# A change to a kernel

A Trainium2 kernel in Tile for eight cores. Each change is traced through the code before it is run; then its result is given, and at the end why.

## The inputs

From the reference program:

~~~python
kernel_name = 'mk_flamingo_gated_d1_seqx_r4_7792cc'
~~~

The reference program's inputs, by name, type and shape, before any split over the cores:

~~~text
x: bfloat16 [16, 128, 1024]
ctx_4096: bfloat16 [16, 128, 1024]
g_xattn: bfloat16 [1]
g_ffn: bfloat16 [1]
L0_xattn_Wq: bfloat16 [1024, 1024]
L0_xattn_Wk: bfloat16 [1024, 256]
L0_xattn_Wv: bfloat16 [1024, 256]
L0_xattn_Wo: bfloat16 [1024, 1024]
L0_ffn_W_gate: bfloat16 [2752, 1024]
L0_ffn_W_up: bfloat16 [2752, 1024]
L0_ffn_W_down: bfloat16 [1024, 2752]
~~~

## The kernel

This version passes the check below.

~~~python
from concourse import bass, mybir
from concourse.libnrt import (
    PhysicalAddress,
    get_dma_mask_from_physical,
    logical_to_physical_core_id,
)
BF = mybir.dt.bfloat16
F32 = mybir.dt.float32
AF = mybir.ActivationFunctionType
ALU = mybir.AluOpType
AX = mybir.AxisListType
ET = mybir.EngineType
GROUPS = [list(range(8))]
ALL8 = ("core_a", "core_b", "hbm")
PIECES = [768, 768, 640, 576]
PIECE_P = [128, 128, 128, 96]
N_ARMS = 512
EPS = 1e-5
def input_shard_spec():
    return {
        "x": (ALL8, None, None),
        "ctx_4096": (ALL8, None, None),
        "L0_ffn_W_gate": (None, ALL8),
        "L0_ffn_W_up": (None, ALL8),
        "L0_ffn_W_down": (ALL8, None),
    }
def kernel(tc, ins, outs):
    nc = tc.nc
    x, ctx = ins["x"], ins["ctx_4096"]
    wq, wk, wv, wo = (ins["L0_xattn_W" + c] for c in "qkvo")
    wg, wu, wd = (ins["L0_ffn_W_" + c] for c in ("gate", "up", "down"))
    out = outs[0]
    with (
        tc.sbuf_pool(name="big", bufs=1) as big,
        tc.sbuf_pool(name="small", bufs=1) as small,
        tc.sbuf_pool(name="rot", bufs=2) as rot,
    ):
        body(tc, nc, big, small, rot, x, ctx, wq, wk, wv, wo, wg, wu, wd,
             ins["g_xattn"], ins["g_ffn"], out)
def body(tc, nc, big, small, rot, x, ctx, wq, wk, wv, wo, wg, wu, wd, g1, g2, out):
    pe, dve, act, pool, sp = nc.tensor, nc.vector, nc.scalar, nc.gpsimd, nc.sync
    def at(shape, off, name, dt=BF):
        return big.tile(shape, dt, name=name, offset=off)
    OW = [0, 24576, 49152, 69632]
    ctx_s = at([128, 2, 1024], 69632, "ctx_s")
    ctxT = at([128, 8, 256], 73728, "ctxT")
    xn = at([128, 2, 1024], 77824, "xn")
    xnT = at([128, 8, 256], 81920, "xnT")
    wk_s = at([128, 8, 256], 88064, "wk_s")
    wv_s = at([128, 8, 256], 92160, "wv_s")
    wq_r = at([128, 8, 1024], 49152, "wq_r")
    wq_s = at([128, 8, 2, 4, 4, 32], 96256, "wq_s")
    wo_s = at([128, 8, 1024], 112640, "wo_s")
    on = 135168
    ngu = []
    for i, w in enumerate(PIECES):
        r = w // PIECE_P[i]
        ngu.append(at([PIECE_P[i], 2, r, 128], on, f"ngu{i}"))
        on += 2 * r * 256
    nd = at([128, 2752], 146944, "nd")
    os_ = 152448
    sgu = []
    for i, w in enumerate(PIECES):
        sgu.append(at([128, 2, w], os_, f"sgu{i}"))
        os_ += 4 * w
    sd = [at([128, 11, 128], 163456 + i * 2816, f"sd{i}") for i in range(2)]
    x_s = at([128, 2, 1024], 169088, "x_s")
    qT = at([128, 2, 2, 4, 128], 173184, "qT")
    kT = at([128, 2, 256], 177280, "kT")
    V = at([128, 2, 8, 34], 178304, "V")
    x1 = at([128, 2, 1024], 187648, "x1", F32)
    gb = small.tile([128, 2], BF, name="gb")
    act.dma_start(out=gb[:, 0:1], in_=g1[None, :].to_broadcast([128, 1]))
    act.dma_start(out=gb[:, 1:2], in_=g2[None, :].to_broadcast([128, 1]))
    for b in range(2):
        sp.dma_start(out=ctx_s[:, b, :], in_=ctx[b])
        act.dma_start(out=x_s[:, b, :], in_=x[b])
    sp.dma_start(out=wk_s[:], in_=wk[:, :].rearrange("(k p) n -> p k n", p=128))
    sp.dma_start(out=wv_s[:], in_=wv[:, :].rearrange("(k p) n -> p k n", p=128))
    wqv = wq[:, :].rearrange("(k p) n -> p k n", p=128)
    for i in range(2):
        sp.dma_start(out=wq_r[:, :, i * 512:(i + 1) * 512], in_=wqv[:, :, i * 512:(i + 1) * 512])
    f0 = 0
    for i, w in enumerate(PIECES):
        for j, src in enumerate((wg, wu)):
            sp.dma_start(
                out=ngu[i][:, j, :, :],
                in_=src[f0:f0 + w, :].rearrange("(p r) d -> p r d", p=PIECE_P[i]),
            )
        f0 += w
    sp.dma_start(out=wo_s[:], in_=wo[:, :].rearrange("(k p) n -> p k n", p=128))
    sp.dma_start(out=nd[:], in_=wd[:, :])
    ident = small.tile([128, 128], BF, name="ident")
    pool.memset(ident[:], 0.0)
    pool.affine_select(out=ident[:], in_=ident[:], compare_op=ALU.not_equal, fill=1.0,
                       base=0, pattern=[[-1, 128]], channel_multiplier=1)
    sel = small.tile([128, 4, 128], BF, name="sel")
    dve.memset(sel[:], 0.0)
    for g in range(4):
        dve.tensor_copy(
            out=sel[:, g, :].rearrange("p (a c) -> p a c", a=1),
            in_=ident[:, g:g + 1].rearrange("p (a c) -> p a c", a=1).to_broadcast([128, 1, 128]),
        )
        for h in range(1, 4):
            dve.tensor_tensor(
                out=sel[:, g, :], in0=sel[:, g, :],
                in1=ident[:, 32 * h + g:32 * h + g + 1].to_broadcast([128, 128]), op=ALU.add)
    eps = small.tile([128, 1], F32, name="eps")
    dve.memset(eps[:], EPS)
    dve.memset(V[:, :, :, 32:33], 1.0)
    tg = small.tile([128, 2], F32, name="tg")
    act.activation(out=tg[:], in_=gb[:], func=AF.Tanh)
    act.preload_act_table_set("natural_log_exp_and_others")
    mbuf = [small.tile([128, 4, 32], BF, name=f"mbuf{u}") for u in range(4)]
    for u in range(4):
        pool.memset(mbuf[u][:], 0.0)
    def norm(src, dst, b, tag):
        st = rot.tile([128, 2, 6], F32, name="st" + tag)
        for i in range(2):
            dve.bn_stats(out=st[:, i, :], in_=src[:, b, i * 512:(i + 1) * 512])
        mv = rot.tile([128, 2], F32, name="mv" + tag)
        dve.bn_aggr(out=mv[:], in_=st[:].rearrange("p a c -> p (a c)"))
        rs = rot.tile([128, 1], F32, name="rs" + tag)
        act.activation(out=rs[:], in_=mv[:, 1:2], func=AF.Ln, bias=eps[:])
        act.activation(out=rs[:], in_=rs[:], func=AF.Exp, scale=-0.5)
        dve.tensor_scalar(out=dst[:, b, :], in0=src[:, b, :], scalar1=mv[:, 0:1],
                          scalar2=rs[:], op0=ALU.subtract, op1=ALU.mult)
    with tc.psum_pool(name="pp", bufs=4) as pp:
        def pt(shape, dt=F32):
            return pp.tile(shape, dt, name="p")
        def transposed(src, dst, b, copy):
            t = pt([128, 8, 128], BF)
            for k in range(8):
                pe.transpose(t[:, k, :], src[:, b, k * 128:(k + 1) * 128], ident[:])
            copy(out=dst[:, :, b * 128:(b + 1) * 128], in_=t[:])
        for b in range(2):
            transposed(ctx_s, ctxT, b, act.copy)
        for b in range(2):
            norm(x_s, xn, b, "a")
        for hq in range(2):
            t = pt([128, 256])
            for k in range(8):
                pe.matmul(t[:], lhsT=wk_s[:, k, hq * 128:(hq + 1) * 128], rhs=ctxT[:, k, :],
                          start=k == 0, stop=k == 7)
            act.copy(out=kT[:, hq, :], in_=t[:])
        for b in range(2):
            t = pt([128, 256])
            for k in range(8):
                pe.matmul(t[:], lhsT=ctxT[:, k, b * 128:(b + 1) * 128], rhs=wv_s[:, k, :],
                          start=k == 0, stop=k == 7)
            act.copy(out=V[:, b, :, 0:32], in_=t[:].rearrange("p (h d) -> p h d", d=32))
        for b in range(2):
            transposed(xn, xnT, b, dve.tensor_copy)
        for hq in range(2):
            src = wq_r[:, :, hq * 512:(hq + 1) * 512].rearrange(
                "p k (h g d) -> p k h g d", h=4, g=4)
            for g in range(4):
                (dve if g < 3 else pool).tensor_copy(
                    out=wq_s[:, :, hq, g, :, :], in_=src[:, :, :, g, :])
        for hq in range(2):
            for g2_ in range(2):
                t = pt([128, 2, 256])
                for gi in range(2):
                    g = g2_ * 2 + gi
                    for k in range(8):
                        w = wq_s[:, k, hq, g, :, :]
                        pe.matmul(t[:, gi, :], lhsT=w.rearrange("p h d -> p (h d)"), rhs=xnT[:, k, :], start=k == 0, stop=k == 7)
                for b in range(2):
                    (act.copy if b else dve.tensor_copy)(
                        out=qT[:, hq, b, g2_ * 2:g2_ * 2 + 2, :], in_=t[:, :, b * 128:(b + 1) * 128])
        WGU = []
        WD = []
        def spread_gu(i):
            w, P = PIECES[i], PIECE_P[i]
            r = w // P
            for j in range(2):
                t = pt([128, r, P], BF)
                for q in range(r):
                    pe.transpose(t[:, q, :], ngu[i][:, j, q, :], ident[:P, :P])
                o = sgu[i][:, j, :].rearrange("d (p r) -> d r p", r=r)
                (act.copy if j else dve.tensor_copy)(out=o, in_=t[:])
            d = at([128, 8, 2, w], OW[i], f"WGU{i}")
            WGU.append(d)
            dv = d[:].rearrange("p r j w -> p r (j w)")
            with tc.collective(replica_groups=GROUPS, shared_outs=[dv], sems=1) as cc:
                inc = cc.remote_dma_broadcast_einops(
                    dv, sgu[i][:].rearrange("p j w -> p (j w)"),
                    remote_sem=cc.sems[0], repeat="R p c -> S p R c")
                cc.wait_inc(cc.sems[0], inc, acquire=[dv])
        def spread_d(i):
            for lo, n in ((0, 6), (6, 5)):
                t = pt([128, n, 128], BF)
                for q in range(n):
                    j = i * 11 + lo + q
                    c = j * 128 if j < 21 else 2624
                    pe.transpose(t[:, q, :], nd[:, c:c + 128], ident[:])
                (dve.tensor_copy if lo else act.copy)(out=sd[i][:, lo:lo + n, :], in_=t[:])
        def send_d(i):
            d = at([128, 8, 11, 128], (88064, 112640)[i], f"WD{i}")
            WD.append(d)
            dv = d[:].rearrange("p r j w -> p r (j w)")
            with tc.collective(replica_groups=GROUPS, shared_outs=[dv], sems=1) as cc:
                inc = cc.remote_dma_broadcast_einops(
                    dv, sd[i][:].rearrange("p j w -> p (j w)"),
                    remote_sem=cc.sems[0], repeat="R p c -> S p R c")
                cc.wait_inc(cc.sems[0], inc, acquire=[dv])
        for i in range(4):
            spread_gu(i)
        for i in range(2):
            spread_d(i)
        attn = at([128, 2, 1024], 135168, "attn")
        attnT = at([128, 8, 256], 139264, "attnT")
        x2n = at([128, 2, 1024], 143360, "x2n")
        x2nT = at([128, 8, 256], 147456, "x2nT")
        with tc.psum_pool(name="ps", bufs=1) as ps:
            for b in range(2):
                for hq in range(2):
                    u = b * 2 + hq
                    s = ps.tile([128, 4, 512], F32, name="s")
                    for g in range(4):
                        for h in range(4):
                            pr = slice(32 * h, 32 * h + 32)
                            pe.matmul(s[:, h, g * 128:(g + 1) * 128], lhsT=qT[pr, hq, b, g, :],
                                      rhs=kT[pr, hq, b * 128:(b + 1) * 128],
                                      start=True, stop=True, tile_position=(32 * h, 0))
                    dve.tensor_reduce(out=mbuf[u][:, :, 0:4],
                                      in_=s[:].rearrange("p h (g k) -> p h g k", g=4),
                                      axis=AX.X, op=ALU.max, negate=True)
                    mt = pt([128, 128], BF)
                    pe.transpose(mt[:], mbuf[u][:].rearrange("p a c -> p (a c)"), ident[:])
                    mT = rot.tile([128, 128], BF, name="mT")
                    act.copy(out=mT[:], in_=mt[:])
                    st_ = ps.tile([128, 4, 512], F32, name="s")
                    for h in range(4):
                        pr = slice(32 * h, 32 * h + 32)
                        pe.matmul(st_[:, h, :], lhsT=kT[pr, hq, b * 128:(b + 1) * 128],
                                  rhs=qT[pr, hq, b, :, :].rearrange("p g q -> p (g q)"),
                                  start=True, stop=False, tile_position=(32 * h, 0))
                    for g in range(4):
                        for h in range(4):
                            pr = slice(32 * h, 32 * h + 32)
                            pe.matmul(st_[:, h, g * 128:(g + 1) * 128], lhsT=sel[pr, g, :],
                                      rhs=mT[pr, :], start=False, stop=g == 3,
                                      tile_position=(32 * h, 0))
                    P = at([128, 4, 4, 128], 179392 + 4096 * (u % 2), f"P{u}")
                    act.activation(out=P[:].rearrange("p h g q -> p h (g q)"), in_=st_[:],
                                   func=AF.Exp, scale=32.0 ** -0.5)
                    for hh in range(2):
                        o = pt([128, 8, 33])
                        for e in range(8):
                            h, g = hh * 2 + e // 4, e % 4
                            pe.matmul(o[:, e, :], lhsT=P[:, h, g, :], rhs=V[:, b, hq * 4 + h, 0:33],
                                      start=True, stop=True)
                        rc = rot.tile([128, 8], F32, name="rc")
                        dve.reciprocal(out=rc[:], in_=o[:, :, 32])
                        c0 = hq * 512 + hh * 256
                        dve.tensor_tensor(
                            out=attn[:, b, c0:c0 + 256].rearrange("p (e d) -> p e d", d=32),
                            in0=o[:, :, 0:32], in1=rc[:].unsqueeze(2).to_broadcast([128, 8, 32]),
                            op=ALU.mult)
                transposed(attn, attnT, b, act.copy)
                for hf in range(2):
                    t = pt([128, 512])
                    for k in range(8):
                        pe.matmul(t[:], lhsT=attnT[:, k, b * 128:(b + 1) * 128],
                                  rhs=wo_s[:, k, hf * 512:(hf + 1) * 512], start=k == 0, stop=k == 7)
                    sl = slice(hf * 512, (hf + 1) * 512)
                    dve.scalar_tensor_tensor(out=x1[:, b, sl], in0=t[:], scalar=tg[:, 0:1],
                                             in1=x_s[:, b, sl], op0=ALU.mult, op1=ALU.add)
                norm(x1, x2n, b, "b")
                transposed(x2n, x2nT, b, dve.tensor_copy)
        for i in range(2):
            send_d(i)
        act.preload_act_table(AF.Silu)
        hT = at([128, 22, 256], 173184, "hT")
        WH = small.tile([128, 8, 128], BF, name="WH")
        for gu in range(2):
            pool.tensor_copy(out=WH[:, :, gu * 64:(gu + 1) * 64], in_=WGU[3][:, :, gu, 512:576])
        pool.memset(hT[0:64, 21, :], 0.0)
        for i in range(4):
            for q in range(PIECES[i] // 128):
                j = 6 * i + q if i < 3 else 17 + q
                t = pt([128, 2, 256])
                for gu in range(2):
                    for k in range(8):
                        pe.matmul(t[:, gu, :], lhsT=WGU[i][:, k, gu, q * 128:(q + 1) * 128],
                                  rhs=x2nT[:, k, :], start=k == 0, stop=k == 7)
                gs = rot.tile([128, 256], BF, name="gs", bufs=3)
                act.activation(out=gs[:], in_=t[:, 0, :], func=AF.Silu)
                dve.tensor_tensor(out=hT[:, j, :], in0=gs[:], in1=t[:, 1, :], op=ALU.mult)
        t = pt([128, 256])
        for k in range(8):
            pe.matmul(t[:], lhsT=WH[:, k, :], rhs=x2nT[:, k, :], start=k == 0, stop=k == 7)
        gs = rot.tile([128, 256], BF, name="gs", bufs=3)
        act.activation(out=gs[64:128, :], in_=t[0:64, :], func=AF.Silu)
        dve.tensor_tensor(out=hT[64:128, 21, :], in0=gs[64:128, :], in1=t[64:128, :], op=ALU.mult)
        outv = out[:, :, :].rearrange("(r b) p d -> b p r d", b=2)
        rv = [at([128, 8, 512], 8192 * pc, f"rv{pc}") for pc in range(4)]
        with (
            tc.psum_pool(name="pd", bufs=4) as pd,
            tc.collective(replica_groups=GROUPS, shared_outs=[r[:] for r in rv], sems=4) as cc,
        ):
            for b in range(2):
                for hf in range(2):
                    pc = b * 2 + hf
                    t = pd.tile([128, 512], F32, name="y")
                    for j in range(22):
                        pe.matmul(t[:], lhsT=hT[:, j, b * 128:(b + 1) * 128],
                                  rhs=WD[j // 11][:, 4 * hf:4 * hf + 4, j % 11, :],
                                  start=j == 0, stop=j == 21)
                    y = at([128, 512], 169088 + 1024 * pc, f"y{pc}")
                    dve.scalar_tensor_tensor(out=y[:], in0=t[:], scalar=tg[:, 1:2],
                                             in1=x1[:, b, hf * 512:(hf + 1) * 512],
                                             op0=ALU.mult, op1=ALU.add)
                    gather(tc, nc, cc, cc.sems[pc], y, rv[pc], outv[b][:, :, hf * 512:(hf + 1) * 512])
def gather(tc, nc, cc, sem, y, rv, ov):
    for arm in tc.SwitchCoreId([ET.Pool, ET.SP], n=N_ARMS):
        rank = arm.logical % 8
        me = int(arm) % 128
        to = logical_to_physical_core_id(arm.logical - rank, arm.node_id_4, trn_type="TRN2")
        if rank == 0:
            cc.wait_entry_barrier(synchronizes=[rv[:]])
            nc.sync.dma_start(out=ov[:, 0, :], in_=y[:])
            cc.wait_inc(sem, 7 * 4, acquire=[rv[:]])
            nc.sync.dma_start(out=ov[:, 1:8, :], in_=rv[:, 1:8, :])
        else:
            mask = get_dma_mask_from_physical(me, to)
            lanes = [e for e in range(16) if mask >> e & 1][:4]
            pa = PhysicalAddress.from_phys(to)
            cc.remote_dma(rv[:, rank, :], y[:], remote_sem=sem, pid=pa.pnc, routing_id=pa.rid,
                          dma_engine_mask=sum(1 << e for e in lanes))
~~~

## The check

Each version is built for the chip and then run in the instruction-level simulator with its race detector on. The run must end, and the outputs must be finite and agree with the reference within bounds. A version can fail by a data race, a semaphore race, a deadlock, NaN or inf, wrong values, a read of memory that it has not written, or a refusal by the build. The simulator fills memory that was never written with NaN and refuses most reads of bytes that still belong to an earlier tile. Tile gives a tile its slot at its first write; tiles of one tag take their slots in the order in which the code first writes them, while other ready work may be reordered; a deadlock over slots is found when the kernel is built.

## Change 1, to the kernel above

~~~diff
--- before.py
+++ after.py
@@ -16,6 +16,7 @@
 PIECE_P = [128, 128, 128, 96]
 N_ARMS = 512
 EPS = 1e-5
+LAST = [(0, 0, 512), (0, 512, 512), (1, 0, 512), (1, 512, 256), (1, 768, 256)]
 def input_shard_spec():
     return {
         "x": (ALL8, None, None),
@@ -69,51 +70,47 @@
     kT = at([128, 2, 256], 177280, "kT")
     V = at([128, 2, 8, 34], 178304, "V")
     x1 = at([128, 2, 1024], 187648, "x1", F32)
+    act.preload_act_table_set("natural_log_exp_and_others")
     gb = small.tile([128, 2], BF, name="gb")
     act.dma_start(out=gb[:, 0:1], in_=g1[None, :].to_broadcast([128, 1]))
     act.dma_start(out=gb[:, 1:2], in_=g2[None, :].to_broadcast([128, 1]))
     for b in range(2):
         sp.dma_start(out=ctx_s[:, b, :], in_=ctx[b])
-        act.dma_start(out=x_s[:, b, :], in_=x[b])
     sp.dma_start(out=wk_s[:], in_=wk[:, :].rearrange("(k p) n -> p k n", p=128))
+    for b in range(2):
+        sp.dma_start(out=x_s[:, b, :], in_=x[b])
     sp.dma_start(out=wv_s[:], in_=wv[:, :].rearrange("(k p) n -> p k n", p=128))
     wqv = wq[:, :].rearrange("(k p) n -> p k n", p=128)
     for i in range(2):
         sp.dma_start(out=wq_r[:, :, i * 512:(i + 1) * 512], in_=wqv[:, :, i * 512:(i + 1) * 512])
-    f0 = 0
-    for i, w in enumerate(PIECES):
+    def load_share(i):
+        f0, w = sum(PIECES[:i]), PIECES[i]
         for j, src in enumerate((wg, wu)):
             sp.dma_start(
                 out=ngu[i][:, j, :, :],
                 in_=src[f0:f0 + w, :].rearrange("(p r) d -> p r d", p=PIECE_P[i]),
             )
-        f0 += w
+    load_share(0)
+    load_share(1)
     sp.dma_start(out=wo_s[:], in_=wo[:, :].rearrange("(k p) n -> p k n", p=128))
+    load_share(2)
+    load_share(3)
     sp.dma_start(out=nd[:], in_=wd[:, :])
     ident = small.tile([128, 128], BF, name="ident")
     pool.memset(ident[:], 0.0)
     pool.affine_select(out=ident[:], in_=ident[:], compare_op=ALU.not_equal, fill=1.0,
                        base=0, pattern=[[-1, 128]], channel_multiplier=1)
     sel = small.tile([128, 4, 128], BF, name="sel")
-    dve.memset(sel[:], 0.0)
-    for g in range(4):
-        dve.tensor_copy(
-            out=sel[:, g, :].rearrange("p (a c) -> p a c", a=1),
-            in_=ident[:, g:g + 1].rearrange("p (a c) -> p a c", a=1).to_broadcast([128, 1, 128]),
-        )
-        for h in range(1, 4):
-            dve.tensor_tensor(
-                out=sel[:, g, :], in0=sel[:, g, :],
-                in1=ident[:, 32 * h + g:32 * h + g + 1].to_broadcast([128, 128]), op=ALU.add)
+    sel1 = small.tile([128, 4], F32, name="sel1")
+    dve.tensor_reduce(out=sel1[:], in_=ident[:].rearrange("p (h r) -> p r h", h=4)[:, 0:4, :],
+                      axis=AX.X, op=ALU.add)
+    dve.tensor_copy(out=sel[:], in_=sel1[:].unsqueeze(2).to_broadcast([128, 4, 128]))
     eps = small.tile([128, 1], F32, name="eps")
     dve.memset(eps[:], EPS)
     dve.memset(V[:, :, :, 32:33], 1.0)
-    tg = small.tile([128, 2], F32, name="tg")
-    act.activation(out=tg[:], in_=gb[:], func=AF.Tanh)
-    act.preload_act_table_set("natural_log_exp_and_others")
-    mbuf = [small.tile([128, 4, 32], BF, name=f"mbuf{u}") for u in range(4)]
-    for u in range(4):
-        pool.memset(mbuf[u][:], 0.0)
+    mbuf = [small.tile([128, 4, 32], BF, name=f"mbuf{u}") for u in range(8)]
+    for u in range(8):
+        (pool if u > 1 else dve).memset(mbuf[u][:], 0.0)
     def norm(src, dst, b, tag):
         st = rot.tile([128, 2, 6], F32, name="st" + tag)
         for i in range(2):
@@ -125,18 +122,23 @@
         act.activation(out=rs[:], in_=rs[:], func=AF.Exp, scale=-0.5)
         dve.tensor_scalar(out=dst[:, b, :], in0=src[:, b, :], scalar1=mv[:, 0:1],
                           scalar2=rs[:], op0=ALU.subtract, op1=ALU.mult)
+    def transposed(pl, src, dst, b, copy):
+        t = pl.tile([128, 8, 128], BF, name="p")
+        for k in range(8):
+            pe.transpose(t[:, k, :], src[:, b, k * 128:(k + 1) * 128], ident[:])
+        copy(out=dst[:, :, b * 128:(b + 1) * 128], in_=t[:])
+    attn = at([128, 2, 1024], 199936, "attn")
+    attnT = at([128, 8, 256], 92160, "attnT")
+    x2n = at([128, 2, 1024], 88064, "x2n")
+    x2nT = at([128, 8, 256], 195840, "x2nT")
+    tg = small.tile([128, 2], F32, name="tg")
+    WGU = [at([128, 8, 2, w], OW[i], f"WGU{i}") for i, w in enumerate(PIECES)]
+    WD = [at([128, 8, 11, 128], (88064, 112640)[i], f"WD{i}") for i in range(2)]
     with tc.psum_pool(name="pp", bufs=4) as pp:
         def pt(shape, dt=F32):
             return pp.tile(shape, dt, name="p")
-        def transposed(src, dst, b, copy):
-            t = pt([128, 8, 128], BF)
-            for k in range(8):
-                pe.transpose(t[:, k, :], src[:, b, k * 128:(k + 1) * 128], ident[:])
-            copy(out=dst[:, :, b * 128:(b + 1) * 128], in_=t[:])
-        for b in range(2):
-            transposed(ctx_s, ctxT, b, act.copy)
-        for b in range(2):
-            norm(x_s, xn, b, "a")
+        for b in range(2):
+            transposed(pp, ctx_s, ctxT, b, act.copy)
         for hq in range(2):
             t = pt([128, 256])
             for k in range(8):
@@ -144,32 +146,38 @@
                           start=k == 0, stop=k == 7)
             act.copy(out=kT[:, hq, :], in_=t[:])
         for b in range(2):
+            norm(x_s, xn, b, "a")
+        for b in range(2):
             t = pt([128, 256])
             for k in range(8):
                 pe.matmul(t[:], lhsT=ctxT[:, k, b * 128:(b + 1) * 128], rhs=wv_s[:, k, :],
                           start=k == 0, stop=k == 7)
             act.copy(out=V[:, b, :, 0:32], in_=t[:].rearrange("p (h d) -> p h d", d=32))
         for b in range(2):
-            transposed(xn, xnT, b, dve.tensor_copy)
-        for hq in range(2):
+            transposed(pp, xn, xnT, b, dve.tensor_copy)
+        gf = small.tile([128, 2], F32, name="gf")
+        dve.tensor_scalar(out=gf[:], in0=gb[:], scalar1=20.0, scalar2=-20.0, op0=ALU.min, op1=ALU.max)
+        act.activation(out=gf[:], in_=gf[:], func=AF.Exp, scale=2.0)
+        dve.tensor_scalar(out=gf[:], in0=gf[:], scalar1=1.0, scalar2=None, op0=ALU.add)
+        dve.reciprocal(out=gf[:], in_=gf[:])
+        dve.tensor_scalar(out=tg[:], in0=gf[:], scalar1=-2.0, scalar2=1.0, op0=ALU.mult, op1=ALU.add)
+        def q_proj(hq):
             src = wq_r[:, :, hq * 512:(hq + 1) * 512].rearrange(
                 "p k (h g d) -> p k h g d", h=4, g=4)
             for g in range(4):
                 (dve if g < 3 else pool).tensor_copy(
                     out=wq_s[:, :, hq, g, :, :], in_=src[:, :, :, g, :])
-        for hq in range(2):
             for g2_ in range(2):
                 t = pt([128, 2, 256])
                 for gi in range(2):
                     g = g2_ * 2 + gi
                     for k in range(8):
-                        w = wq_s[:, k, hq, g, :, :]
-                        pe.matmul(t[:, gi, :], lhsT=w.rearrange("p h d -> p (h d)"), rhs=xnT[:, k, :], start=k == 0, stop=k == 7)
+                        pe.matmul(t[:, gi, :],
+                                  lhsT=wq_s[:, k, hq, g, :, :].rearrange("p h d -> p (h d)"),
+                                  rhs=xnT[:, k, :], start=k == 0, stop=k == 7)
                 for b in range(2):
                     (act.copy if b else dve.tensor_copy)(
                         out=qT[:, hq, b, g2_ * 2:g2_ * 2 + 2, :], in_=t[:, :, b * 128:(b + 1) * 128])
-        WGU = []
-        WD = []
         def spread_gu(i):
             w, P = PIECES[i], PIECE_P[i]
             r = w // P
@@ -179,14 +187,6 @@
                     pe.transpose(t[:, q, :], ngu[i][:, j, q, :], ident[:P, :P])
                 o = sgu[i][:, j, :].rearrange("d (p r) -> d r p", r=r)
                 (act.copy if j else dve.tensor_copy)(out=o, in_=t[:])
-            d = at([128, 8, 2, w], OW[i], f"WGU{i}")
-            WGU.append(d)
-            dv = d[:].rearrange("p r j w -> p r (j w)")
-            with tc.collective(replica_groups=GROUPS, shared_outs=[dv], sems=1) as cc:
-                inc = cc.remote_dma_broadcast_einops(
-                    dv, sgu[i][:].rearrange("p j w -> p (j w)"),
-                    remote_sem=cc.sems[0], repeat="R p c -> S p R c")
-                cc.wait_inc(cc.sems[0], inc, acquire=[dv])
         def spread_d(i):
             for lo, n in ((0, 6), (6, 5)):
                 t = pt([128, n, 128], BF)
@@ -195,70 +195,62 @@
                     c = j * 128 if j < 21 else 2624
                     pe.transpose(t[:, q, :], nd[:, c:c + 128], ident[:])
                 (dve.tensor_copy if lo else act.copy)(out=sd[i][:, lo:lo + n, :], in_=t[:])
-        def send_d(i):
-            d = at([128, 8, 11, 128], (88064, 112640)[i], f"WD{i}")
-            WD.append(d)
-            dv = d[:].rearrange("p r j w -> p r (j w)")
-            with tc.collective(replica_groups=GROUPS, shared_outs=[dv], sems=1) as cc:
-                inc = cc.remote_dma_broadcast_einops(
-                    dv, sd[i][:].rearrange("p j w -> p (j w)"),
-                    remote_sem=cc.sems[0], repeat="R p c -> S p R c")
-                cc.wait_inc(cc.sems[0], inc, acquire=[dv])
-        for i in range(4):
-            spread_gu(i)
-        for i in range(2):
-            spread_d(i)
-        attn = at([128, 2, 1024], 135168, "attn")
-        attnT = at([128, 8, 256], 139264, "attnT")
-        x2n = at([128, 2, 1024], 143360, "x2n")
-        x2nT = at([128, 8, 256], 147456, "x2nT")
-        with tc.psum_pool(name="ps", bufs=1) as ps:
-            for b in range(2):
-                for hq in range(2):
-                    u = b * 2 + hq
-                    s = ps.tile([128, 4, 512], F32, name="s")
-                    for g in range(4):
-                        for h in range(4):
-                            pr = slice(32 * h, 32 * h + 32)
-                            pe.matmul(s[:, h, g * 128:(g + 1) * 128], lhsT=qT[pr, hq, b, g, :],
-                                      rhs=kT[pr, hq, b * 128:(b + 1) * 128],
-                                      start=True, stop=True, tile_position=(32 * h, 0))
-                    dve.tensor_reduce(out=mbuf[u][:, :, 0:4],
-                                      in_=s[:].rearrange("p h (g k) -> p h g k", g=4),
-                                      axis=AX.X, op=ALU.max, negate=True)
-                    mt = pt([128, 128], BF)
-                    pe.transpose(mt[:], mbuf[u][:].rearrange("p a c -> p (a c)"), ident[:])
-                    mT = rot.tile([128, 128], BF, name="mT")
-                    act.copy(out=mT[:], in_=mt[:])
-                    st_ = ps.tile([128, 4, 512], F32, name="s")
-                    for h in range(4):
+        def send(pairs):
+            views = [(d[:].rearrange("p r j w -> p r (j w)"), s_[:].rearrange("p j w -> p (j w)"))
+                     for d, s_ in pairs]
+            with tc.collective(replica_groups=GROUPS, shared_outs=[d for d, _ in views],
+                               sems=len(views)) as cc:
+                incs = [cc.remote_dma_broadcast_einops(d, s_, remote_sem=cc.sems[n],
+                                                       repeat="R p c -> S p R c")
+                        for n, (d, s_) in enumerate(views)]
+                for n, (d, _) in enumerate(views):
+                    cc.wait_inc(cc.sems[n], incs[n], acquire=[d])
+        with tc.psum_pool(name="ps", bufs=2) as ps:
+            def unit(b, hq, p):
+                u = (hq * 2 + b) * 2 + p
+                s = ps.tile([128, 2, 512], F32, name="s")
+                hs = [2 * p, 2 * p + 1]
+                for g in range(4):
+                    for i, h in enumerate(hs):
                         pr = slice(32 * h, 32 * h + 32)
-                        pe.matmul(st_[:, h, :], lhsT=kT[pr, hq, b * 128:(b + 1) * 128],
-                                  rhs=qT[pr, hq, b, :, :].rearrange("p g q -> p (g q)"),
-                                  start=True, stop=False, tile_position=(32 * h, 0))
-                    for g in range(4):
-                        for h in range(4):
-                            pr = slice(32 * h, 32 * h + 32)
-                            pe.matmul(st_[:, h, g * 128:(g + 1) * 128], lhsT=sel[pr, g, :],
-                                      rhs=mT[pr, :], start=False, stop=g == 3,
-                                      tile_position=(32 * h, 0))
-                    P = at([128, 4, 4, 128], 179392 + 4096 * (u % 2), f"P{u}")
-                    act.activation(out=P[:].rearrange("p h g q -> p h (g q)"), in_=st_[:],
-                                   func=AF.Exp, scale=32.0 ** -0.5)
-                    for hh in range(2):
-                        o = pt([128, 8, 33])
-                        for e in range(8):
-                            h, g = hh * 2 + e // 4, e % 4
-                            pe.matmul(o[:, e, :], lhsT=P[:, h, g, :], rhs=V[:, b, hq * 4 + h, 0:33],
-                                      start=True, stop=True)
-                        rc = rot.tile([128, 8], F32, name="rc")
-                        dve.reciprocal(out=rc[:], in_=o[:, :, 32])
-                        c0 = hq * 512 + hh * 256
-                        dve.tensor_tensor(
-                            out=attn[:, b, c0:c0 + 256].rearrange("p (e d) -> p e d", d=32),
-                            in0=o[:, :, 0:32], in1=rc[:].unsqueeze(2).to_broadcast([128, 8, 32]),
-                            op=ALU.mult)
-                transposed(attn, attnT, b, act.copy)
+                        pe.matmul(s[:, i, g * 128:(g + 1) * 128], lhsT=qT[pr, hq, b, g, :],
+                                  rhs=kT[pr, hq, b * 128:(b + 1) * 128],
+                                  start=True, stop=True, tile_position=(32 * h, 0))
+                dve.tensor_reduce(out=mbuf[u][:, hs[0]:hs[0] + 2, 0:4],
+                                  in_=s[:].rearrange("p h (g k) -> p h g k", g=4),
+                                  axis=AX.X, op=ALU.max, negate=True)
+                mt = pt([128, 128], BF)
+                pe.transpose(mt[:], mbuf[u][:].rearrange("p a c -> p (a c)"), ident[:])
+                mT = rot.tile([128, 128], BF, name="mT")
+                act.copy(out=mT[:], in_=mt[:])
+                st_ = ps.tile([128, 2, 512], F32, name="s")
+                for i, h in enumerate(hs):
+                    pr = slice(32 * h, 32 * h + 32)
+                    pe.matmul(st_[:, i, :], lhsT=kT[pr, hq, b * 128:(b + 1) * 128],
+                              rhs=qT[pr, hq, b, :, :].rearrange("p g q -> p (g q)"),
+                              start=True, stop=False, tile_position=(32 * h, 0))
+                for g in range(4):
+                    for i, h in enumerate(hs):
+                        pr = slice(32 * h, 32 * h + 32)
+                        pe.matmul(st_[:, i, g * 128:(g + 1) * 128], lhsT=sel[pr, g, :],
+                                  rhs=mT[pr, :], start=False, stop=g == 3,
+                                  tile_position=(32 * h, 0))
+                P = at([128, 2, 4, 128], 179392 + 2048 * (u % 4), f"P{u}")
+                act.activation(out=P[:].rearrange("p h g q -> p h (g q)"), in_=st_[:],
+                               func=AF.Exp, scale=32.0 ** -0.5)
+                o = pt([128, 8, 33])
+                for e in range(8):
+                    pe.matmul(o[:, e, :], lhsT=P[:, e // 4, e % 4, :],
+                              rhs=V[:, b, hq * 4 + hs[e // 4], 0:33], start=True, stop=True)
+                rc = rot.tile([128, 8], F32, name="rc")
+                dve.reciprocal(out=rc[:], in_=o[:, :, 32])
+                c0 = hq * 512 + p * 256
+                dve.tensor_tensor(
+                    out=attn[:, b, c0:c0 + 256].rearrange("p (e d) -> p e d", d=32),
+                    in0=o[:, :, 0:32], in1=rc[:].unsqueeze(2).to_broadcast([128, 8, 32]),
+                    op=ALU.mult)
+            def out_proj(b):
+                transposed(pp, attn, attnT, b, act.copy)
                 for hf in range(2):
                     t = pt([128, 512])
                     for k in range(8):
@@ -268,64 +260,93 @@
                     dve.scalar_tensor_tensor(out=x1[:, b, sl], in0=t[:], scalar=tg[:, 0:1],
                                              in1=x_s[:, b, sl], op0=ALU.mult, op1=ALU.add)
                 norm(x1, x2n, b, "b")
-                transposed(x2n, x2nT, b, dve.tensor_copy)
-        for i in range(2):
-            send_d(i)
-        act.preload_act_table(AF.Silu)
-        hT = at([128, 22, 256], 173184, "hT")
+                transposed(pp, x2n, x2nT, b, dve.tensor_copy)
+            q_proj(0)
+            unit(0, 0, 0)
+            unit(0, 0, 1)
+            q_proj(1)
+            unit(1, 0, 0)
+            unit(1, 0, 1)
+            spread_gu(0)
+            spread_gu(1)
+            send([(WGU[0], sgu[0]), (WGU[1], sgu[1])])
+            unit(0, 1, 0)
+            unit(0, 1, 1)
+            out_proj(0)
+            unit(1, 1, 0)
+            unit(1, 1, 1)
+            spread_gu(2)
+            spread_gu(3)
+            send([(WGU[2], sgu[2]), (WGU[3], sgu[3])])
+            spread_d(0)
+            spread_d(1)
+            out_proj(1)
+            send([(WD[0], sd[0]), (WD[1], sd[1])])
+    act.preload_act_table(AF.Silu)
+    hT = at([128, 22, 256], 173184, "hT")
+    dve.memset(hT[0:64, 21, :], 0.0)
+    with tc.psum_pool(name="pf", bufs=4) as pf, tc.psum_pool(name="pd", bufs=4) as pd:
+        def gate_up(t, i, q, cols):
+            for gu in range(2):
+                for k in range(8):
+                    pe.matmul(t[:, gu, cols], lhsT=WGU[i][:, k, gu, q * 128:(q + 1) * 128],
+                              rhs=x2nT[:, k, cols], start=k == 0, stop=k == 7)
+        def swish(t, j):
+            gs = rot.tile([128, 256], BF, name="gs", bufs=3)
+            act.activation(out=gs[:], in_=t[:, 0, :], func=AF.Silu)
+            dve.tensor_tensor(out=hT[:, j, :], in0=gs[:], in1=t[:, 1, :], op=ALU.mult)
+        first = [pf.tile([128, 2, 256], F32, name="f") for _ in range(4)]
+        for b in range(2):
+            for q in range(4):
+                gate_up(first[q], 0, q, slice(b * 128, (b + 1) * 128))
+        for q in range(4):
+            swish(first[q], q)
+        for i in range(4):
+            for q in range(4 if i == 0 else 0, PIECES[i] // 128):
+                t = pf.tile([128, 2, 256], F32, name="f")
+                gate_up(t, i, q, slice(0, 256))
+                swish(t, 6 * i + q if i < 3 else 17 + q)
         WH = small.tile([128, 8, 128], BF, name="WH")
         for gu in range(2):
-            pool.tensor_copy(out=WH[:, :, gu * 64:(gu + 1) * 64], in_=WGU[3][:, :, gu, 512:576])
-        pool.memset(hT[0:64, 21, :], 0.0)
-        for i in range(4):
-            for q in range(PIECES[i] // 128):
-                j = 6 * i + q if i < 3 else 17 + q
-                t = pt([128, 2, 256])
-                for gu in range(2):
-                    for k in range(8):
-                        pe.matmul(t[:, gu, :], lhsT=WGU[i][:, k, gu, q * 128:(q + 1) * 128],
-                                  rhs=x2nT[:, k, :], start=k == 0, stop=k == 7)
-                gs = rot.tile([128, 256], BF, name="gs", bufs=3)
-                act.activation(out=gs[:], in_=t[:, 0, :], func=AF.Silu)
-                dve.tensor_tensor(out=hT[:, j, :], in0=gs[:], in1=t[:, 1, :], op=ALU.mult)
-        t = pt([128, 256])
+            dve.tensor_copy(out=WH[:, :, gu * 64:(gu + 1) * 64], in_=WGU[3][:, :, gu, 512:576])
+        t = pf.tile([128, 256], F32, name="f")
         for k in range(8):
             pe.matmul(t[:], lhsT=WH[:, k, :], rhs=x2nT[:, k, :], start=k == 0, stop=k == 7)
         gs = rot.tile([128, 256], BF, name="gs", bufs=3)
         act.activation(out=gs[64:128, :], in_=t[0:64, :], func=AF.Silu)
         dve.tensor_tensor(out=hT[64:128, 21, :], in0=gs[64:128, :], in1=t[64:128, :], op=ALU.mult)
         outv = out[:, :, :].rearrange("(r b) p d -> b p r d", b=2)
-        rv = [at([128, 8, 512], 8192 * pc, f"rv{pc}") for pc in range(4)]
-        with (
-            tc.psum_pool(name="pd", bufs=4) as pd,
-            tc.collective(replica_groups=GROUPS, shared_outs=[r[:] for r in rv], sems=4) as cc,
-        ):
-            for b in range(2):
-                for hf in range(2):
-                    pc = b * 2 + hf
-                    t = pd.tile([128, 512], F32, name="y")
-                    for j in range(22):
-                        pe.matmul(t[:], lhsT=hT[:, j, b * 128:(b + 1) * 128],
-                                  rhs=WD[j // 11][:, 4 * hf:4 * hf + 4, j % 11, :],
-                                  start=j == 0, stop=j == 21)
-                    y = at([128, 512], 169088 + 1024 * pc, f"y{pc}")
-                    dve.scalar_tensor_tensor(out=y[:], in0=t[:], scalar=tg[:, 1:2],
-                                             in1=x1[:, b, hf * 512:(hf + 1) * 512],
-                                             op0=ALU.mult, op1=ALU.add)
-                    gather(tc, nc, cc, cc.sems[pc], y, rv[pc], outv[b][:, :, hf * 512:(hf + 1) * 512])
+        off, rv, ys = 0, [], []
+        for n, (b, c0, w) in enumerate(LAST):
+            rv.append(at([128, 8, w], 16 * off, f"rv{n}"))
+            ys.append(at([128, w], 169088 + 2 * off, f"y{n}"))
+            off += w
+        with tc.collective(replica_groups=GROUPS, shared_outs=[r[:] for r in rv],
+                           sems=len(LAST)) as cc:
+            for n, (b, c0, w) in enumerate(LAST):
+                t = pd.tile([128, w], F32, name="y")
+                for j in range(22):
+                    pe.matmul(t[:], lhsT=hT[:, j, b * 128:(b + 1) * 128],
+                              rhs=WD[j // 11][:, c0 // 128:(c0 + w) // 128, j % 11, :],
+                              start=j == 0, stop=j == 21)
+                dve.scalar_tensor_tensor(out=ys[n][:], in0=t[:], scalar=tg[:, 1:2],
+                                         in1=x1[:, b, c0:c0 + w], op0=ALU.mult, op1=ALU.add)
+                gather(tc, nc, cc, cc.sems[n], ys[n], rv[n], outv[b][:, :, c0:c0 + w])
+def lanes(arm, rank):
+    base = arm.logical - arm.logical % 8
+    src, to = (logical_to_physical_core_id(base + r, arm.node_id_4, trn_type="TRN2")
+               for r in (rank, 0))
+    return PhysicalAddress.from_phys(to), get_dma_mask_from_physical(src, to)
 def gather(tc, nc, cc, sem, y, rv, ov):
     for arm in tc.SwitchCoreId([ET.Pool, ET.SP], n=N_ARMS):
         rank = arm.logical % 8
-        me = int(arm) % 128
-        to = logical_to_physical_core_id(arm.logical - rank, arm.node_id_4, trn_type="TRN2")
         if rank == 0:
             cc.wait_entry_barrier(synchronizes=[rv[:]])
             nc.sync.dma_start(out=ov[:, 0, :], in_=y[:])
-            cc.wait_inc(sem, 7 * 4, acquire=[rv[:]])
+            total = sum(lanes(arm, r)[1].bit_count() for r in range(1, 8))
+            cc.wait_inc(sem, total, acquire=[rv[:]])
             nc.sync.dma_start(out=ov[:, 1:8, :], in_=rv[:, 1:8, :])
         else:
-            mask = get_dma_mask_from_physical(me, to)
-            lanes = [e for e in range(16) if mask >> e & 1][:4]
-            pa = PhysicalAddress.from_phys(to)
+            pa, mask = lanes(arm, rank)
             cc.remote_dma(rv[:, rank, :], y[:], remote_sem=sem, pid=pa.pnc, routing_id=pa.rid,
-                          dma_engine_mask=sum(1 << e for e in lanes))
+                          dma_engine_mask=mask)
~~~

### Trace

1. Hunks in order.
- `LAST`: five output pieces, widths 512, 512, 512, 256, 256.
- Table preload moved to the top; the `x_s` loads moved to the sync queue; share loads interleaved with `wo_s`.
- `sel` is built through the new `sel1` [128,4] F32; `mbuf` grows from 4 to 8 tiles; the Tanh is removed.
- `transposed` takes a pool. `attn`, `attnT`, `x2n`, `x2nT` get new offsets; `WGU`, `WD` are made early.
- `gf` computes tanh through Exp; projections become `q_proj(hq)`.
- Sends are paired, with two semaphores per collective.
- `ps` goes to bufs=2 with two-bank tiles; attention is split into 8 `unit` calls; `P` is halved.
- The FFN uses pools `pf` and `pd`, four `first` tiles with column halves; `WH` copies and the `hT` memset move to Vector.
- The final gather has five pieces and semaphores; `lanes` gives the full mask and `total`.

2. Does `sel` hold the same values? `ident` as "p (h r) -> p r h", rows 0:4, reduced over h gives `sel1[p, r] = sum_h ident[p, 32h+r]`: 1 when p mod 32 = r, else 0. p=0 gives r=0; p=37 gives r=5, so zeros; p=99 gives r=3. The old loop added the same four columns. The sum is in F32, then broadcast to bf16, exact for 0 and 1.

3. Is `tg` still tanh? Clamp to ±20, exp(2g), +1, reciprocal, times -2, +1: 1 - 2/(e^{2g}+1) = tanh g. The largest value is e^40, finite in F32. `gb` is filled by two DMAs into both columns before the read. `tg` is first written by the last `tensor_scalar`, and first read in `out_proj(0)`, later in the code.

4. Map of fixed offsets, end bytes in brackets: WGU0 0 [24576], WGU1 [49152], WGU2 [69632], WGU3 [88064], WD0 88064 [110592], WD1 112640 [135168], ngu [146944], nd [152448], sgu [163456], sd [169088], x_s [173184], qT [177280], kT [178304], V [179392], P [187584], x1 187648 [195840], x2nT 195840 [199936], attn 199936 [204032]. The last two are new ground and meet no other fixed tile.

5. Does it fit? Small pool at 32-byte padding: gb 32, ident 256, sel 1024, sel1 32, eps 32, mbuf 8·256 = 2048, tg 32, gf 32, WH 2048: 5536. Rot: statistics (64+32+32)·2·2 = 512, mT 512, rc 64, gs 3·512 = 1536: 2624. The sum is 204032 + 5536 + 2624 = 212192. The Trainium skill gives about 208 KiB usable per partition after the descriptor scratch, about 212,800 bytes. About 600 bytes remain; an unseen reserve by the builder is the only threat.

6. Do overlapping tiles hand over in first-write order?
- `x2n` (88064) lies on `wk_s`, read last in the kT products; `attnT` (92160) lies on `wv_s`, read last for V. Both are first written in `out_proj(0)`.
- WGU2 covers `wq_r`, read last by the copies in `q_proj(1)`. WGU3 covers `ctx_s`, `ctxT`, `xn`, `xnT`; the last reader is the q products of `q_proj(1)`. The send of these comes after `unit(1,1,1)`.
- WD0 covers `wk_s`, `x2n`, `attnT`, `wq_s`; WD1 covers `wo_s`. All are read last in `out_proj(1)`, and `send([(WD[0]...` follows it.
- Making WGU and WD early does not claim bytes, since the slot comes with the first write. No tile needs bytes whose last reader comes later in the code, so no cycle over slots appears.

7. `P` offsets: unit order gives u = 0,1,2,3,4,5,6,7, so 179392 + 2048·(u%4). u=4 reuses P0's bytes after the products of unit 0. P7 ends at 187584, below x1. `hT` (173184 to 184448) covers qT, kT, V and P tiles, with first write `dve.memset(hT[0:64, 21, :]` after all units. The `ys` end at 173184, over `x_s`, which `out_proj(1)` read last.

8. PSUM banks. pp takes 4, ps takes 2 slots · 2 banks = 4: eight. Later pf 4 + pd 4 = 8, after the first pair of pools closes. The fifth y tile takes slot 0 after the first `scalar_tensor_tensor` has read it.

9. Could two row tiles write one bank together? In unit p=0, h=0 writes bank 0 of the slot and h=1 writes bank 1; p=1 uses rows 64 and 96. Within one tile each bank sees one row tile. A slot passes on only after Vector (`s`) or Scalar (`st_`) has read it, which puts the earlier matmuls before the later ones.

10. Written bits. In `st_`, `start=True` covers all 512 columns of the bank, then four `start=False` adds go to disjoint column quarters: each adds once. In `first`, q=0, b=0 finishes both gu groups over cols 0:128; b=1 then starts at 128:256 and clears the bits of the bank, not the data. No earlier group is still open, so nothing is lost, and all 2·256 columns are written before `swish`.

11. `mbuf[u]`: all eight zeroed in full, then `[:, hs[0]:hs[0]+2, 0:4]` is written. For p=1 this fills heads 2 and 3, whose transposed rows 64..67 and 96..99 are what `mT[pr, :]` and `sel[pr, g, :]` pick. The output of `unit` goes to c0 = hq·512 + p·256; V index hq·4 + hs[e//4]. For e=0 at p=1, h=2, g=0: column hq·512+256, matching the old hh=1. `attn` row b is full before `out_proj(b)`: units (b,0,0), (b,0,1), (b,1,0), (b,1,1) all precede it. V columns 0:33 are all written; column 33 is not read.

12. Does Pool get stuck in a collective while something needs it? Pool's wq_s copies and memsets come before the first send; WH and hT are now on Vector. The order of sends is the same on all cores. In each send both broadcasts are issued before either wait, with separate `cc.sems[n]`, so one payload's increments cannot satisfy the other's wait. The inner workings of the entry barrier are left out of the print.

13. FFN indices: i=0 q 0..3 from `first`, then 4,5; i=1 gives 6..11, i=2 12..16, i=3 17..20; hT 21 holds 64 zero rows plus 64 from WH. 22 slots are filled. The 22nd down block starts at 2624, so its first 64 rows are duplicates met by zeros.

14. Last products: c0//128 gives WD blocks 0:4, 4:8, 0:4, 4:6, 6:8, with widths 512,512,512,256,256, matching `t`. rv offsets 0, 8192, 16384, 24576, 28672, end 32768, over WGU0 and part of WGU1, both read before by the gate and up products; peers are held by the collective's shared outputs.

15. Is the new count right? Before, each sender used 4 lanes and the wait was 7·4, so one increment per lane. Now the sender's mask is `lanes(arm, rank)`, and rank 0 sums `lanes(arm, r)[1].bit_count()` for r = 1..7 with the same base and node id. Sender r computes the identical call, so both sides agree whatever the masks hold. The old source was `int(arm) % 128`; the new one maps the logical id. Whether these are equal is in the unseen helper, but the destination already used that form. Each piece has its own semaphore. Whether `remote_dma` accepts every full mask also lies outside the print.

16. Vector operands: both PSUM sources in `hT` products and `scalar_tensor_tensor` are single, the other input is in SBUF. `WH` copies are SBUF to SBUF. Legal.

17. Weighing: no certain fault was found. The riskiest new accesses are the full-lane gather, closed by `total = sum(lanes(arm, r)[1].bit_count() ...)`, and the space sum, closed with about 600 bytes left. The forecast is a pass; the leading alternatives are a build refusal over space or a mask whose use is not as counted.

Verdict before the run: it passes the check (chance of passing: 77 in 100).

### Result

The version passed the check.

## Why change 1 passed

A near version deadlocked:

~~~text
concourse.bass_interp.DeadlockException: Deadlock detected!
Tile attn_178 (needed by I-379, InstTensorTensor from kernel.py::248) is waiting for a slot of tag 'offset=135168 bytes=4096 bufs=1 align_bytes=32' of pool 'big' (bufs=1); live tiles on the bytes of that tag's free slots: ngu0_112, ngu1_113.
Tile rc_497 (needed by I-498, InstReciprocal from kernel.py::246) is waiting for a slot of tag 'rc' (without tag= or offset=, a tile's tag is its name) of pool 'rot' (bufs=2); all of that tag's slots are held by rc_377, rc_416.
[cut]
~~~

From that version to this one:

~~~diff
--- before.py
+++ after.py
@@ -128,8 +128,8 @@
             pe.transpose(t[:, k, :], src[:, b, k * 128:(k + 1) * 128], ident[:])
         copy(out=dst[:, :, b * 128:(b + 1) * 128], in_=t[:])
-    attn = at([128, 2, 1024], 135168, "attn")
-    attnT = at([128, 8, 256], 139264, "attnT")
-    x2n = at([128, 2, 1024], 143360, "x2n")
-    x2nT = at([128, 8, 256], 147456, "x2nT")
+    attn = at([128, 2, 1024], 199936, "attn")
+    attnT = at([128, 8, 256], 92160, "attnT")
+    x2n = at([128, 2, 1024], 88064, "x2n")
+    x2nT = at([128, 8, 256], 195840, "x2nT")
     tg = small.tile([128, 2], F32, name="tg")
     WGU = [at([128, 8, 2, w], OW[i], f"WGU{i}") for i, w in enumerate(PIECES)]
~~~

The easiest place to break is the first write of `attn`. The change moves `unit(0, 0, 0)` ahead of `spread_gu(0)`, so the tile is first written while the shares still await their transposes.

The line that keeps it right is `attn = at([128, 2, 1024], 199936, "attn")`. It starts where `x2nT` ends (195840 + 4096) and overlaps no other fixed tile.

In the near version `attn` took 135168 to 139264. `ngu0` is 135168 to 138240 and `ngu1` 138240 to 141312, exactly the live tiles that the message names. Their last readers are in `spread_gu(0)` and `spread_gu(1)`, after four units. The `tensor_tensor` into `attn` could not run, so `rc_377` and `rc_416` stayed held. The `o` tiles of tag `p` likely stayed held too, so the later transposes, which need that tag in code order, could not free the shares.

The `attnT` and `x2n` lines matter alike (not run one by one): `out_proj(0)` precedes `spread_gu(2)` and `spread_d(0)`, and the old `attnT` and `x2n` lay over `ngu1`, `ngu2`, `ngu3` and `nd`. Now `attnT` and `x2n` lie on `wv_s` and `wk_s`, read earlier.

The kernel before the change ran every spread before attention. The rule, first writes of one tag in code order, is stated with the check. The printed part of the message shows the waits for `attn` and `rc`; the wait of the spreads on tag `p`, which closes the cycle, is inferred.

On a chip. No chip run of this version is shown, and a pass in the simulator leaves that open.

The trace in hindsight. The forecast was right. Steps 4 and 6 decide it: `attn` and `x2nT` on "new ground", the others on bytes read earlier. Neither step notes that `attn` is now written before `ngu0` and `ngu1` are read, and step 17 ranks other places as riskiest.

One false statement, step 6: "All are read last in `out_proj(1)`". That holds for `x2n`, `attnT` and `wo_s`; `wk_s` is last read in the kT products and `wq_s` in `q_proj(1)`. The order stays safe.

Step 5 recounts to 212192, leaving about 600 bytes. Steps 12 and 15 leave the entry barrier, the core mapping and the full masks to unseen code; the pass settles these, and the space, for the check only.

To carry over. When work is moved ahead of a stage that reads staged inputs, compare the byte range of each tile the moved work first writes with every staged tile whose last reader is now later, above all where both stages draw from one PSUM tag.
